# A change to a kernel

A Trainium2 kernel in raw Bass. Each change is traced through the code before it is run; then its result is given, and at the end why.

## The inputs

The reference program's inputs, by name, type and shape:

~~~text
x: float32 [6250, 96]
src: int32 [200000]
dst: int32 [200000]
edge_attr_32: float32 [200000, 32]
L0_gnn_W: float32 [96, 96]
L0_gnn_att_src: float32 [4, 24]
L0_gnn_att_dst: float32 [4, 24]
L0_gnn_gat_bias: float32 [96]
L0_gnn_proj_W: float32 [96, 96]
L0_gnn_proj_b: float32 [96]
L0_gnn_ln_g: float32 [96]
L0_gnn_ln_b: float32 [96]
L1_gnn_W1_msg: float32 [96, 96]
L1_gnn_W1_edge: float32 [32, 96]
L1_gnn_W1_root: float32 [96, 96]
L1_gnn_b1: float32 [96]
L1_gnn_W2_msg: float32 [96, 96]
L1_gnn_W2_edge: float32 [32, 96]
L1_gnn_W2_root: float32 [96, 96]
L1_gnn_b2: float32 [96]
L2_gnn_W1_l: float32 [96, 96]
L2_gnn_b1: float32 [96]
L2_gnn_W1_r: float32 [96, 96]
L2_gnn_W2_l: float32 [96, 96]
L2_gnn_b2: float32 [96]
L2_gnn_W2_r: float32 [96, 96]
L3_gnn_W1: float32 [96, 96]
L3_gnn_b1: float32 [96]
L3_gnn_W2: float32 [96, 96]
L3_gnn_b2: float32 [96]
L3_gnn_W3: float32 [96, 96]
L3_gnn_b3: float32 [96]
~~~

## The kernel

This version passes the check below. Parts that the changes do not touch are left out, as marked.

~~~python
from contextlib import ExitStack
import concourse.bass as bass
from concourse import mybir
P = 128
NODES = 6250
EDGES = 200000
DIM = 96
HEADS = 4
HDIM = DIM // HEADS
EDGE_DIM = 32
NB = -(-NODES // P)
NPAD = NB * P
LAST = NODES - (NB - 1) * P
GB = 7
NG = NB // GB
S = 8
T = -(-EDGES // (P * 2 * S)) * 2 * S
EPAD = P * T
ITERS = T // (2 * S)
SAMPLES = 7
RUN = T // SAMPLES
assert RUN * SAMPLES == T
HW = HDIM + 1
SW = HEADS * HW
W0 = SW + HEADS
BIG = 1e30
OUT_COLS = 256
CB = NB + 1
ROW = 64 * P
KC = 7
NK = NB // KC
CS = 4
ZEROED = 4
ZERO_ITERS = -(-2 * CB // ZEROED) + 1
BETWEEN = 8 * 2 * CS
FULL_ITERS = (T - BETWEEN - 2 * (ITERS - ZERO_ITERS)) // (2 * CS) - ITERS
COUNTING = [(0, 0, ZERO_ITERS, 0), (0, ZERO_ITERS, ITERS, 1), (1, 0, ITERS, CS),
            (2, 0, FULL_ITERS, CS), (2, FULL_ITERS, ITERS, 0)]
assert ZEROED * (ZERO_ITERS - 1) == 2 * CB
assert sum(2 * n * (end - start) for _, start, end, n in COUNTING) + BETWEEN == T
F32 = mybir.dt.float32
I32 = mybir.dt.int32
BF16 = mybir.dt.bfloat16
ALU = mybir.AluOpType
ACT = mybir.ActivationFunctionType
AX = mybir.AxisListType
ATT, PROJ, MAX1, MAX2, MEAN1, MEAN2, GCN1, GCN2, GCN3 = range(9)
PHASE_COLS = [W0 + HEADS, DIM] + [2 * DIM] * 4 + [DIM] * 3
PASS_OF_PHASE = {ATT: 0, MAX1: 1, MAX2: 2, MEAN1: 3, MEAN2: 4, GCN1: 5, GCN2: 6, GCN3: 7}
GATHER_PASSES = 3
MAX_PASSES = (1, 2)
def counted_before(part):
    earlier = COUNTING[:COUNTING.index(part)]
    return (sum(2 * n * (end - start) for _, start, end, n in earlier) + (BETWEEN if part[0] > 0 else 0),
            sum(end - start for _, start, end, n in earlier if n))
def out_group_base(phase, kind):
    n = 0
    for f in range(9):
        if f == phase and kind == "rows":
            return n
        n += NG
        if PASS_OF_PHASE.get(f, GATHER_PASSES) < GATHER_PASSES:
            if f == phase:
                return n
            n += NG
def build(nc, x, src, dst, dst_before, edge_attr, att_W, att_src, att_dst, gat_bias, proj_WT, proj_b, ln_g, ln_b,
          m1_msg, m1_edge, m1_root, m1_b, m2_msg, m2_edge, m2_root, m2_b,
          s1_l, s1_b, s1_r, s2_l, s2_b, s2_r, g1_W, g1_b, g2_W, g2_b, g3_W, g3_b, out):
    ctx = ExitStack()
    def sb(name, shape, dt=F32):
        return ctx.enter_context(nc.sbuf_tensor(name, shape, dt))
    def sem(name):
        return ctx.enter_context(nc.semaphore(name))
    table0 = nc.dram_tensor("table0", (NPAD, W0), F32, kind="Internal").ap()
    table = nc.dram_tensor("table", (NPAD, DIM), F32, kind="Internal").ap()
    hist0 = nc.dram_tensor("hist0", (EPAD, W0), F32, kind="Internal").ap()
    hist = nc.dram_tensor("hist", (EPAD, DIM), F32, kind="Internal").ap()
    counts16 = nc.dram_tensor("counts16", (CB * P, ROW), BF16, kind="Internal").ap()
    cells = nc.dram_tensor("cells", (P, T), I32, kind="Internal").ap()
    counts = nc.dram_tensor("counts", (CB * P, ROW), F32, kind="Internal").ap()
    ad_nodes = nc.dram_tensor("ad_nodes", (NPAD, HEADS), F32, kind="Internal").ap()
    ad_starts = nc.dram_tensor("ad_starts", (EPAD, HEADS), F32, kind="Internal").ap()
    last_row = nc.dram_tensor("last_row", (NPAD,), F32, kind="Internal").ap()
    start_row = nc.dram_tensor("start_row", (NPAD + 1,), F32, kind="Internal").ap()
    X = sb("X", [P, NB, DIM])
    CG = sb("CG", [P, 4 * S * W0 + NB * DIM])
    C = CG[:, 4 * S * W0:].rearrange("p (b w) -> p b w", w=DIM)
    TB = sb("TB", [P, NB * W0])
    TB0 = TB[:, :].rearrange("p (b w) -> p b w", w=W0)
    TBW = TB[:, 0:NB * DIM].rearrange("p (b w) -> p b w", w=DIM)
    EG = sb("EG", [P, NB * W0])
    EG0 = EG[:, :].rearrange("p (b w) -> p b w", w=W0)
    EGW = EG[:, 0:NB * DIM].rearrange("p (b w) -> p b w", w=DIM)
    ARENA = sb("ARENA", [P, T * HEADS])
    AD = ARENA[:, :].rearrange("p (t h) -> p t h", h=HEADS)
    ROWB = ARENA[:, 0:NPAD]
    R = ARENA[:, 0:NB * DIM].rearrange("p (b w) -> p b w", w=DIM)
    CQ = ARENA[:, 0:NB * W0].rearrange("p (b w) -> p b w", w=W0)
    SEL = sb("SEL", [P, NPAD])
    EDG = sb("EDG", [P, 4, T])
    SRC, CELL = EDG[:, 0, :].bitcast(I32), EDG[:, 3, :].bitcast(I32)
    same, reset = EDG[:, 1, :], EDG[:, 2, :]
    CNT = EDG[:, :, :].rearrange("p a t -> p (a t)").rearrange("p (c k m) -> p c k m", c=NK, k=KC)
    CNT16 = EDG[:, :, :].rearrange("p a t -> p (a t)").bitcast(BF16).rearrange("p (c m) -> p c m", c=NK)[
        :, :, 0:KC * P].rearrange("p c (k m) -> p c k m", k=KC)
    G = CG[:, 0:2 * S * W0].rearrange("p (s w) -> p s w", s=2)
    H = CG[:, 2 * S * W0:4 * S * W0].rearrange("p (s w) -> p s w", s=2)
    PARTS = CG[:, 0:NB * 3 * DIM // 2].bitcast(BF16).rearrange("p (b w) -> p b w", w=3 * DIM)
    MOST = CG[:, NB * 3 * DIM // 2:NB * 3 * DIM // 2 + KC * P].bitcast(BF16).rearrange("p (a m) -> p a m", a=2)
    SEL16 = SEL[:, 0:NPAD // 2].bitcast(BF16)
    Q_REST = SEL[:, NPAD // 2 + 512:NPAD // 2 + 512 + W0]
    Q_PARTS = SEL[:, NPAD // 2 + 640:NPAD // 2 + 640 + 3 * W0 // 2].bitcast(BF16).rearrange("p (a w) -> p a w", a=3)
    LEAD_SUM = SEL[:, NPAD // 2:NPAD // 2 + DIM]
    LEAD_REST = SEL[:, NPAD // 2 + DIM:NPAD // 2 + 2 * DIM]
    LEAD_PARTS = SEL[:, NPAD // 2 + 2 * DIM:NPAD // 2 + 2 * DIM + 3 * DIM // 2].bitcast(BF16)
    G0 = G[:, :, :].rearrange("p s (k w) -> p s k w", w=W0)
    H0 = H[:, :, :].rearrange("p s (k w) -> p s k w", w=W0)
    GW = G[:, :, 0:S * DIM].rearrange("p s (k w) -> p s k w", w=DIM)
    HWD = H[:, :, 0:S * DIM].rearrange("p s (k w) -> p s k w", w=DIM)
    EAZ = sb("EAZ", [P, 2 * S * P])
    EA = EAZ[0:EDGE_DIM, :].rearrange("p (s k m) -> p s k m", s=2, k=S)
    cidx = sb("cidx", [P, 2, CS], I32)
    between_cells = sb("between_cells", [P, 2 * CS], I32)
    count_one = sb("count_one", [P, 2], BF16)
    lead = sb("lead", [P, 1])
    chunk_f = sb("chunk_f", [P, 1])
    chunk_i = sb("chunk_i", [P, 1], I32)
    idx = sb("idx", [P, 2, S], I32)
    Zs = sb("Zs", [P, S, HEADS])
    Rm = sb("Rm", [P, S + 1, HEADS])
    EX = sb("EX", [P, 2, S, HEADS])
    WR = sb("WR", [DIM, 9, 2 * DIM])
    WE = sb("WE", [EDGE_DIM, 2, DIM])
    attv = sb("attv", [DIM, 2, DIM])
    attp = sb("attp", [DIM, 2, DIM])
    gbT = sb("gbT", [DIM, 1])
    rows = sb("rows", [P, 10, DIM])
    XTQ = sb("XTQ", [SW, 2 * GB * P])
    XT = XTQ[0:DIM, :].rearrange("k (j m) -> k j m", j=2)
    STG = sb("STG", [P, 2 * GB * DIM])
    most_all = sb("most_all", [P, 1])
    most_row = sb("most_row", [1, 1])
    large = sb("large", [1, 1], I32)
    ident = sb("ident", [P, P])
    ones = sb("ones", [P, P])
    onesrow = sb("onesrow", [P, W0])
    node_i = sb("node_i", [P, NB], I32)
    node_f = sb("node_f", [P, NB])
    bound_i = sb("bound_i", [P, 1], I32)
    ones_b = sb("ones_b", [P, 2], BF16)
    zeros_b = sb("zeros_b", [P, NB + 1], BF16)
    samples = sb("samples", [P, SAMPLES])
    run_f = sb("run_f", [P, NB])
    run_i = sb("run_i", [P, NB], I32)
    inner = sb("inner", [P, NB])
    all_edges = sb("all_edges", [1, 1])
# ... lines 157 to 172 left out
    nf = sb("nf", [P, NB])
    last_i = sb("last_i", [P, NB], I32)
    start_i = sb("start_i", [P, NB], I32)
    ADN = sb("ADN", [P, NB, HEADS])
    small_G = G[:, :, :].rearrange("p s w -> p (s w)")[:, 0:6 * NB * HEADS].rearrange("p (a b h) -> p a b h", a=6, h=HEADS)
    E3, zself, mx, rden = small_G[:, 0:3], small_G[:, 3], small_G[:, 4], small_G[:, 5]
    stat = sb("stat", [P, 2, NB])
    dst0 = sb("dst0", [P, 1], I32)
    F0 = sb("F0", [P, W0 + SW])
    QT = XTQ[:, 0:4 * P].rearrange("k (a m) -> k a m", a=4)
    Q = sb("Q", [P, W0])
    LEADS = EG[:, 0:T]
    COLF = EG[:, T:2 * T]
    COLI = EG[:, 2 * T:3 * T].bitcast(I32)
    NODE_IOTA = ARENA[:, 0:NPAD].bitcast(I32)
    DST = C[:, :, :].rearrange("p b d -> p (b d)")[:, 0:T].bitcast(I32)
    PREV = C[:, :, :].rearrange("p b d -> p (b d)")[:, T:2 * T].bitcast(I32)
    BEYOND = SEL[:, :].bitcast(BF16).rearrange("p (s n) -> p s n", s=2)
    RUNS = EG[:, 0:2 * GB * RUN].bitcast(I32).rearrange("p (s j r) -> p s j r", s=2, j=GB)
    BELOW = EG[:, 2 * GB * RUN:3 * GB * RUN].rearrange("p (j r) -> p j r", j=GB)
    psX = ctx.enter_context(nc.psum_tensor("psX", [P, 1024], F32))
    psO = ctx.enter_context(nc.psum_tensor("psO", [P, 2048], F32))
    psA = ctx.enter_context(nc.psum_tensor("psA", [P, 512], F32))
    psB = ctx.enter_context(nc.psum_tensor("psB", [P, 512], F32))
    OUTG = psO[:, 0:GB * OUT_COLS].rearrange("p (j c) -> p j c", c=OUT_COLS)
    ETERM = psO[:, :].rearrange("p (s b c) -> p s b c", s=2, b=2)
# ... lines 199 to 208 left out
    out_ready = sem("out_ready")
    out_used = sem("out_used")
    table_made = sem("table_made")
    table_stored = sem("table_stored")
    edges_loaded = sem("edges_loaded")
    beyond_ready = sem("beyond_ready")
    beyond_added = sem("beyond_added")
    runs_wanted = sem("runs_wanted")
    runs_loaded = [sem("runs_loaded0"), sem("runs_loaded1")]
    runs_read = sem("runs_read")
    starts_out = sem("starts_out")
    starts_stored = sem("starts_stored")
    ends_back = sem("ends_back")
    small_ready = sem("small_ready")
    small_done = sem("small_done")
    rows_out = sem("rows_out")
    ends_stored = sem("ends_stored")
    rowb_used = sem("rowb_used")
    rowb_loaded = sem("rowb_loaded")
    node_idx = sem("node_idx")
    zero_ready = sem("zero_ready")
    starts_zeroed = sem("starts_zeroed")
    ad_made = sem("ad_made")
    ad_stored = sem("ad_stored")
    ad_scattered = sem("ad_scattered")
    ad_loaded = sem("ad_loaded")
    ad_first = sem("ad_first")
    gathered = [sem("gathered0"), sem("gathered1")]
    counts_zeroed = sem("counts_zeroed")
    counted_edges = sem("counted_edges")
    between_ready = sem("between_ready")
    cells_ready = [sem("cells_ready0"), sem("cells_ready1")]
    piece_loaded = [sem(f"piece_loaded{c}") for c in range(NK)]
    pieces_used = sem("pieces_used")
    pieces_seen = sem("pieces_seen")
    cells_made = sem("cells_made")
    cells_stored = sem("cells_stored")
    recount_ready = sem("recount_ready")
    recount_cell = sem("recount_cell")
    recounted = sem("recounted")
    again_loaded = [sem(f"again_loaded{c}") for c in range(NK)]
    again_used = sem("again_used")
    again_summed = sem("again_summed")
    again_taken = sem("again_taken")
    again_step = sem("again_step")
    large_known = sem("large_known")
    rest_made = sem("rest_made")
    second_made = sem("second_made")
    parts_made = sem("parts_made")
    leads_ready = sem("leads_ready")
    sums_ready = [sem("sums_ready0"), sem("sums_ready1")]
    sums_used = [sem("sums_used0"), sem("sums_used1")]
    iota_wanted = sem("iota_wanted")
    iota_made = sem("iota_made")
    idx_ready = [sem("idx_ready0"), sem("idx_ready1")]
    rows_used = [sem("rows_used0"), sem("rows_used1")]
    block_done = [sem("block_done0"), sem("block_done1")]
    hist_stored = [sem("hist_stored0"), sem("hist_stored1")]
    ea_loaded = [sem("ea_loaded0"), sem("ea_loaded1")]
    eterm_ready = [sem("eterm_ready0"), sem("eterm_ready1")]
    exp_in = sem("exp_in")
# ... lines 270 to 274 left out
    turn = {e: sem(f"turn_{e}") for e in ("pe", "act", "dve", "pool", "sp")}
# ... lines 276 to 280 left out
    input_loads = [(X[:, 0:NB - 1, :], x[0:(NB - 1) * P, :].rearrange("(b p) d -> p b d", p=P)),
                   (X[0:LAST, NB - 1, :], x[(NB - 1) * P:NODES, :]),
                   (WR[:, 0, 0:SW].rearrange("k (h w) -> k h w", w=HW)[:, :, 0:HDIM],
                    att_W.rearrange("k (h w) -> k h w", w=HDIM)),
                   (attv[:, 0, :], att_src.rearrange("h k -> (h k)").partition_broadcast(DIM)),
# ... lines 286 to 295 left out
    ALL_LOADED = 16 * len(input_loads)
    edge_loads = [(DST, dst), (PREV, dst_before), (SRC[:, :], src)]
    EDGES_LOADED = 16 * len(edge_loads)
    @block.gpsimd
    def _(pool):
        nc.gpsimd.memset(ident[:, :], 0.0).then_inc(turn["pool"], 1)
        pool.wait_ge(turn["pool"], 1)
        nc.gpsimd.affine_select(out=ident[:, :], in_=ident[:, :], compare_op=ALU.not_equal, fill=1.0, base=0,
                                pattern=[[-1, P]], channel_multiplier=1).then_inc(consts_made, 1)
        nc.gpsimd.iota(NODE_IOTA, pattern=[[1, NPAD]], base=0, channel_multiplier=0).then_inc(consts_made, 1)
        nc.gpsimd.iota(node_i[:, :], pattern=[[P, NB]], base=0, channel_multiplier=1).then_inc(consts_made, 1)
        nc.gpsimd.iota(bound_i[:, :], pattern=[[0, 1]], base=T, channel_multiplier=T).then_inc(consts_made, 1)
        nc.gpsimd.iota(chunk_i[:, :], pattern=[[0, 1]], base=0, channel_multiplier=1).then_inc(consts_made, 1)
        pool.wait_ge(runs_wanted, 1)
        dst_runs = dst.rearrange("p (r c) -> (p r) c", c=RUN)
        for b in range(NB):
# ... lines 312 to 314 left out
            pool.indirect_dma_start(out=RUNS[:, g % 2, j, :], out_offset=None, in_=dst_runs,
                                    in_offset=bass.IndirectOffsetOnAxis(ap=run_i[:, b:b + 1], axis=0)
                                    ).then_inc(runs_loaded[g % 2], 16)
        pool.wait_ge(node_idx, 1)
        pool.wait_ge(ad_made, 1)
        pool.wait_ge(starts_zeroed, 16)
        for b in range(NB):
            pool.indirect_dma_start(out=ad_starts, out_offset=bass.IndirectOffsetOnAxis(ap=start_i[:, b:b + 1], axis=0),
                                    in_=ADN[:, b, :], in_offset=None,
                                    bounds_check=EPAD - 1, oob_is_err=False).then_inc(ad_scattered, 16)
        pool.wait_ge(ad_stored, 16)
        pool.wait_ge(ad_loaded, 16)
        pool.indirect_dma_start(out=AD[:, 0, :], out_offset=None, in_=ad_nodes,
                                in_offset=bass.IndirectOffsetOnAxis(ap=dst0[:, 0:1], axis=0)).then_inc(ad_first, 16)
        def second_and_third_parts(n):
            with pool.Fori(0, NG) as g:
                here = bass.ds(g * GB, GB)
                pool.wait_ge(rest_made, g + (n * NG + 1))
                pool.sem_inc(turn["pool"], 1)
                nc.gpsimd.tensor_copy(PARTS[:, here, DIM:2 * DIM], EGW[:, here, :]).then_inc(second_made, 1)
                pool.wait_ge(second_made, g + (n * NG + 1))
                pool.sem_inc(turn["pool"], 1)
                nc.gpsimd.tensor_tensor(PARTS[:, here, 2 * DIM:3 * DIM], EGW[:, here, :], PARTS[:, here, DIM:2 * DIM],
                                        ALU.subtract).then_inc(parts_made, 1)
        count_cells = counts16.rearrange("r (c o) -> (r c) o", o=1)
        def count_edges(column, cells):
            pool.indirect_dma_start(out=count_cells, out_offset=bass.IndirectOffsetOnAxis(ap=cells, axis=0),
                                    in_=count_one[:, column:column + 1], in_offset=None,
                                    compute_op=ALU.add).then_inc(counted_edges, 16)
        def gather_part(q, tab, width, first, end, counting, steps0, slots0):
            with pool.Fori(first, end) as i:
                for s in range(2):
                    if counting:
                        pool.wait_ge(cells_ready[s], i + (slots0 - first + 1))
                        pool.sem_inc(turn["pool"], 1)
                    pool.wait_ge(idx_ready[s], i + (q * ITERS + 1))
                    pool.sem_inc(turn["pool"], 1)
                    pool.wait_ge(rows_used[s], i + (q * ITERS + 1))
                    pool.sem_inc(turn["pool"], 1)
                    done = 0
                    for k in range(S):
                        pool.indirect_dma_start(
                            out=G[:, s, k * width:(k + 1) * width], out_offset=None, in_=tab,
                            in_offset=bass.IndirectOffsetOnAxis(ap=idx[:, s, k:k + 1], axis=0)).then_inc(
                                gathered[s], 16)
                        if counting and (k + 1) % (S // counting) == 0:
                            pool.wait_ge(counted_edges, i * (16 * 2 * counting)
                                         + 16 * (steps0 - first * 2 * counting + s * counting + done + 1))
                            pool.sem_inc(turn["pool"], 1)
                            count_edges(1, cidx[:, s, done:done + 1])
                            done += 1
        for q in range(GATHER_PASSES):
            tab = table0 if q == 0 else table
            rec = hist0 if q == 0 else hist
            width = W0 if q == 0 else DIM
            pool.wait_ge(table_stored, 16 * NG * (q + 1))
            for part in [c for c in COUNTING if c[0] == q]:
                _, first, end, counting = part
                steps0, slots0 = counted_before(part)
                if counting and steps0 == 0:
                    pool.wait_ge(counts_zeroed, 16 * 2 * CB)
                    pool.wait_ge(cells_ready[0], 1)
                    count_edges(0, cidx[:, 0, 0:1])
                gather_part(q, tab, width, first, end, counting, steps0, slots0)
            pool.wait_ge(hist_stored[0], 32 + 16 * ITERS * (q + 1))
            pool.wait_ge(hist_stored[1], 32 + 16 * ITERS * (q + 1))
            pool.wait_ge(end_free, q + 1)
            for b in range(NB):
                pool.indirect_dma_start(
                    out=EG[:, b * width:(b + 1) * width], out_offset=None, in_=rec,
                    in_offset=bass.IndirectOffsetOnAxis(ap=last_i[:, b:b + 1], axis=0)).then_inc(end_gathered[b // GB], 16)
            if q == 0:
                before = counted_before(COUNTING[2])[0] - BETWEEN
                with pool.Fori(0, BETWEEN // (2 * CS)) as i:
                    nc.gpsimd.tensor_copy(between_cells[:, :], CELL[:, bass.ds(i * (2 * CS) + before, 2 * CS)]
                                          ).then_inc(between_ready, 1)
                    pool.wait_ge(between_ready, i + 1)
                    pool.sem_inc(turn["pool"], 1)
                    for k in range(2 * CS):
                        pool.wait_ge(counted_edges, i * (16 * 2 * CS) + 16 * (before + k + 1))
                        pool.sem_inc(turn["pool"], 1)
                        count_edges(1, between_cells[:, k:k + 1])
                    pool.wait_ge(counted_edges, i * (16 * 2 * CS) + 16 * (before + 2 * CS + 1))
                    pool.sem_inc(turn["pool"], 1)
        pool.wait_ge(iota_wanted, 1)
        nc.gpsimd.iota(NODE_IOTA, pattern=[[1, NPAD]], base=0, channel_multiplier=0).then_inc(iota_made, 1)
        second_and_third_parts(0)
        pool.wait_ge(large_known, 1)
        flag = pool.value_load(large[0:1, 0:1], min_val=0, max_val=1)
        with pool.If(flag == 1):
            pool.wait_ge(recount_ready, 16 * (CB + 1))
            with pool.Fori(0, T) as t:
                nc.gpsimd.tensor_copy(cidx[:, 0, 0:1], CELL[:, bass.ds(t, 1)]).then_inc(recount_cell, 1)
                pool.wait_ge(recount_cell, t + 1)
                pool.sem_inc(turn["pool"], 1)
                pool.indirect_dma_start(out=counts.rearrange("r (c o) -> (r c) o", o=1),
                                        out_offset=bass.IndirectOffsetOnAxis(ap=cidx[:, 0, 0:1], axis=0),
                                        in_=ones[:, 0:1], in_offset=None, compute_op=ALU.add).then_inc(recounted, 16)
                pool.wait_ge(recounted, t * 16 + 16)
                pool.sem_inc(turn["pool"], 1)
        for n in range(1, 8 - GATHER_PASSES):
            second_and_third_parts(n)
    @block.sync
    def _(sp):
        for a, b in edge_loads:
            sp.dma_start(a, b).then_inc(edges_loaded, 16)
        sp.wait_ge(pads_zeroed, 1)
        for a, b in input_loads:
            sp.dma_start(a, b).then_inc(inputs_loaded, 16)
        sp.wait_ge(filled, 1)
        hv0 = hist0.rearrange("(p t) w -> p (t w)", p=P)
        hv = hist.rearrange("(p t) w -> p (t w)", p=P)
        for s in range(2):
            sp.dma_start(hv0[:, s * S * W0:(s + 1) * S * W0], H[:, s, :]).then_inc(hist_stored[s], 16)
            sp.dma_start(hv[:, s * S * DIM:(s + 1) * S * DIM], H[:, s, 0:S * DIM]).then_inc(hist_stored[s], 16)
        sp.wait_ge(zero_ready, 1)
        sp.dma_start(ad_starts.rearrange("(p a t) h -> p a (t h)", p=P, a=NK),
                     EAZ[:, 0:KC * P].unsqueeze(1).broadcast_to([P, NK, KC * P])).then_inc(starts_zeroed, 16)
        sp.dma_start(start_row[NPAD:NPAD + 1].rearrange("(a b) -> a b", b=1), all_edges[:, :]).then_inc(starts_stored, 16)
        ea = edge_attr
        def store_table(q):
            tab = (table0 if q == 0 else table).rearrange("(b p) w -> p b w", p=P)
            tv = TB0 if q == 0 else TBW
            with sp.Fori(0, NG) as g:
                sp.wait_ge(table_made, g + (q * NG + 1))
                sp.dma_start(tab[:, bass.ds(g * GB, GB), :], tv[:, bass.ds(g * GB, GB), :]).then_inc(table_stored, 16)
        def edge_pass(q):
            rec = hv0 if q == 0 else hv
            width = W0 if q == 0 else DIM
            if q in MAX_PASSES:
                sp.wait_ge(counts_zeroed, 16 * 2 * CB)
                for s in range(2):
                    if q == MAX_PASSES[1]:
                        sp.wait_ge(eterm_ready[s], ITERS)
                    sp.dma_start(EA[:, s, :, :], ea[:, s * S:(s + 1) * S, :]).then_inc(ea_loaded[s], 16)
            def store(i, s):
                sp.wait_ge(block_done[s], i + (q * ITERS + 1))
                sp.dma_start(rec[:, bass.ds(i * (2 * S * width) + s * S * width, S * width)],
                             H[:, s, 0:S * width]).then_inc(hist_stored[s], 16)
            if q in MAX_PASSES:
                n0 = MAX_PASSES.index(q) * ITERS
                with sp.Fori(0, ITERS - 1) as i:
                    for s in range(2):
                        store(i, s)
                        sp.wait_ge(eterm_ready[s], i + (n0 + 1))
                        sp.dma_start(EA[:, s, :, :], ea[:, bass.ds(i * (2 * S) + (s * S + 2 * S), S), :]).then_inc(ea_loaded[s], 16)
                for s in range(2):
                    sp.wait_ge(block_done[s], (q + 1) * ITERS)
                    sp.dma_start(rec[:, (T - 2 * S + s * S) * width:(T - 2 * S + s * S + S) * width],
                                 H[:, s, 0:S * width]).then_inc(hist_stored[s], 16)
            else:
                with sp.Fori(0, ITERS) as i:
                    for s in range(2):
                        store(i, s)
# ... lines 469 to 471 left out
        sp.wait_ge(starts_out, 1)
        sp.dma_start(start_row[0:NPAD].rearrange("(a b) -> a b", b=P), starts[:, :]).then_inc(starts_stored, 16)
        sp.wait_ge(starts_stored, 32)
        sp.dma_start(ends[:, :], start_row[1:NPAD + 1].rearrange("(a b) -> a b", b=P)).then_inc(ends_back, 16)
        sp.wait_ge(rows_out, 1)
        sp.dma_start(last_row.rearrange("(a b) -> a b", b=P), lastf[:, :]).then_inc(ends_stored, 16)
        sp.wait_ge(ends_stored, 16)
        sp.dma_start(ROWB, last_row[0:NPAD].partition_broadcast(P)).then_inc(rowb_loaded, 16)
        sp.wait_ge(rowb_used, 1)
        sp.dma_start(ROWB, start_row[0:NPAD].partition_broadcast(P)).then_inc(rowb_loaded, 16)
        sp.wait_ge(rowb_used, 2)
        sp.wait_ge(ad_scattered, 16 * NB)
        sp.dma_start(ARENA[:, :], ad_starts.rearrange("(p t) h -> p (t h)", p=P)).then_inc(ad_loaded, 16)
        sp.wait_ge(cells_made, 1)
        sp.dma_start(cells, CELL).then_inc(cells_stored, 16)
        for q in range(GATHER_PASSES):
            if q > 0:
                store_table(q)
            edge_pass(q)
        sp.wait_ge(counted_edges, 16 * (T + 1))
        sp.wait_ge(rows_ready, MEAN1 * NG)
        blocks = counts.rearrange("(b p) c -> b p c", p=P)
# ... lines 494 to 513 left out
        with sp.If(flag == 1):
            sp.wait_ge(cells_stored, 16)
            sp.dma_start(CELL, cells).then_inc(recount_ready, 16)
            with sp.Fori(0, CB) as b:
                sp.dma_start(blocks[bass.ds(b, 1), :, 0:NB * P].rearrange("a p (k c) -> (a p) k c", k=NK),
                             EAZ[:, 0:KC * P].unsqueeze(1).broadcast_to([P, NK, KC * P])).then_inc(recount_ready, 16)
            sp.wait_ge(recounted, 16 * T)
            with sp.Fori(0, CB) as b:
# ... lines 522 to 538 left out
    def _(pe):
# ... lines 540 to 542 left out
            def transpose_group(g, j):
                pe.wait_ge(staged, g + (f * NG + 1))
                pe.sem_inc(turn["pe"], 1)
                for k in range(GB):
                    mm = pe.transpose(psX[0:DIM, k * P:(k + 1) * P],
                                      STG[:, (j * GB + k) * DIM:(j * GB + k + 1) * DIM], ident[:, :])
                mm.then_inc(transposed, 1)
            def multiply_group(g, j):
                pe.wait_ge(out_used, g + (base + 1))
                pe.sem_inc(turn["pe"], 1)
                for k in range(GB):
                    mm = pe.matmul(OUTG[:, k, 0:cols], XT[:, j, k * P:(k + 1) * P], WR[:, f, 0:cols], start=True, stop=True)
                mm.then_inc(out_ready, 1)
# ... lines 556 to 564 left out
        def edge_terms(q):
            n0 = MAX_PASSES.index(q) * ITERS
            pe.wait_ge(out_used, out_group_base({1: MAX1, 2: MAX2}[q], "carry") + 1)
            with pe.Fori(0, ITERS) as i:
                for s in range(2):
                    pe.wait_ge(ea_loaded[s], i * 16 + 16 * (n0 + 1))
                    pe.sem_inc(turn["pe"], 1)
                    pe.wait_ge(rows_used[s], i + (q * ITERS + 1))
                    pe.sem_inc(turn["pe"], 1)
                    for k in range(S):
# ... lines 575 to 636 left out
            def wait_small():
                small[0] += 1
                pe.wait_ge(small_ready, small[0])
# ... lines 640 to 664 left out
        def add_sample(j, last):
            for b in range(NB):
                mm = pe.matmul(psA[:, b:b + 1], BEYOND[:, j, b * P:(b + 1) * P], ones_b[:, 0:1], start=False, stop=last,
                               skip_group_check=True)
            mm.then_inc(beyond_added, 1)
# ... lines 670 to 719 left out
    def _(act):
# ... lines 721 to 723 left out
            def stage(g):
                if f > 0:
                    act.wait_ge(rows_ready, (f - 1) * NG + g + 1)
                    act.sem_inc(turn["act"], 1)
                if g >= 2:
                    act.wait_ge(transposed, f * NG + g - 1)
                nc.scalar.copy(STG[:, g % 2 * GB * DIM:(g % 2 + 1) * GB * DIM].rearrange("p (j d) -> p j d", d=DIM),
                               rowsrc[:, g * GB:(g + 1) * GB, :]).then_inc(staged, 1)
# ... lines 732 to 748 left out
        def load_pieces(n, exact16):
# ... lines 750 to 752 left out
            if n == 0:
                act.wait_ge(counted_edges, 16 * (T + 1))
                act.wait_ge(rows_ready, MEAN1 * NG)
            with act.Fori(0, CB) as b:
# ... lines 757 to 763 left out
        def zero_counts(rows64):
            act.dma_start(counts16[rows64, 0:NB * P].rearrange("p (a c) -> p a c", a=NK),
                          EAZ[0:64, 0:KC * P // 2].bitcast(BF16).unsqueeze(1).broadcast_to([64, NK, KC * P])).then_inc(counts_zeroed, 16)
        def next_cells(count, steps, s):
            nc.scalar.copy(cidx[:, s, 0:count], CELL[:, steps]).then_inc(cells_ready[s], 1)
        counted_last = [0]
        def edge_pass(q):
            def weights(i, s):
                act.wait_ge(exp_in, i * 2 + (s + 1))
                nc.scalar.activation(EX[:, :, :, :], EX[:, :, :, :], ACT.Exp).then_inc(exp_done, 1)
            def next_indices(i, s, steps):
                act.wait_ge(gathered[s], i * (16 * S) + 16 * S * (q * ITERS + 1))
                act.sem_inc(turn["act"], 1)
                nc.scalar.copy(idx[:, s, :], SRC[:, steps]).then_inc(idx_ready[s], 1)
            for part in [c for c in COUNTING if c[0] == q]:
                _, first, end, counting = part
                steps0, _ = counted_before(part)
                if counting:
                    for s in range(2):
                        if steps0:
                            act.wait_ge(counted_edges, 16 * (steps0 - (1 - s) * counted_last[0] + 1))
                            act.sem_inc(turn["act"], 1)
                        next_cells(counting, slice(steps0 + s * counting, steps0 + (s + 1) * counting), s)
                    counted_last[0] = counting
                with act.Fori(first, end - 1) as i:
# ... lines 789 to 791 left out
                    for s in range(2):
# ... lines 793 to 795 left out
                        if counting:
                            act.wait_ge(counted_edges, i * (16 * 2 * counting)
                                        + 16 * (steps0 - first * 2 * counting + (s + 1) * counting + 1))
                            act.sem_inc(turn["act"], 1)
# ... lines 800 to 809 left out
        def exp(ap):
            exps[0] += 1
            act.wait_ge(exp_in, exps[0])
            nc.scalar.activation(ap, ap, ACT.Exp).then_inc(exp_done, 1)
        roots = [0]
        def root(ap):
            roots[0] += 1
            act.wait_ge(sqrt_in, roots[0])
            nc.scalar.activation(ap, ap, ACT.Sqrt).then_inc(sqrt_done, 1)
# ... lines 819 to 850 left out
    def _(dve):
        steps = [0, 0]
        def link(ins, behind=0):
            steps[0] += 1
            ins.then_inc(dve_step, 1)
            dve.wait_ge(dve_step, steps[1] + (steps[0] - behind))
        def per(v, n, w):
            return v.unsqueeze(2).broadcast_to([P, n, w])
        def row(j, n):
            return rows[:, j:j + 1, :].broadcast_to([P, n, DIM])
        tt = nc.vector.tensor_tensor
        ts = nc.vector.tensor_scalar
        stt = nc.vector.scalar_tensor_tensor
# ... lines 864 to 910 left out
        SPLIT_LINKS = 2
        PROJ_LINKS = 7
        def split(here, g):
            n0 = steps[0]
            steps[1] = g * SPLIT_LINKS
            rest = EGW[:, here, :]
            link(nc.vector.tensor_copy(PARTS[:, here, 0:DIM], TBW[:, here, :]))
            link(tt(rest, TBW[:, here, :], PARTS[:, here, 0:DIM], ALU.subtract))
            dve.sem_inc(rest_made, 1)
            steps[0] = n0
        def center(V, tmp, here):
            link(nc.vector.reduce_sum(stat[:, 0, here], V, AX.X))
            link(ts(stat[:, 0, here], stat[:, 0, here], 1.0 / DIM, None, ALU.mult))
            link(tt(V, V, stat[:, 0, here].unsqueeze(2).broadcast_to([P, GB, DIM]), ALU.subtract))
            link(tt(tmp, V, V, ALU.mult))
            link(nc.vector.reduce_sum(stat[:, 1, here], tmp, AX.X))
# ... lines 927 to 952 left out
        def node_rows(f):
            with dve.Fori(0, NG) as g:
                take_rows(f, g, bass.ds(g * GB, GB))
            if f in (MEAN1, MEAN2, GCN1, GCN2, GCN3):
                steps[0] += SPLIT_LINKS * NG
                steps[1] = 0
            if f == PROJ:
                steps[0] += PROJ_LINKS * NG
                steps[1] = 0
            rows_taken(f)
        def rows_taken(f):
            if f in PASS_OF_PHASE:
                dve.wait_ge(table_made, (PASS_OF_PHASE[f] + 1) * NG)
            dve.wait_ge(out_used, out_group_base(f, "rows") + NG + 1)
        for g in range(NG):
            here = slice(g * GB, (g + 1) * GB)
            dve.wait_ge(out_ready, g + 1)
            tt(TB0[:, here, :], OUTG[:, :, 0:W0], onesrow[:, :].unsqueeze(1).broadcast_to([P, GB, W0]),
               ALU.add).then_inc(table_made, 1)
            ts(ADN[:, here, :], OUTG[:, :, W0:W0 + HEADS], 1.0, None, ALU.mult).then_inc(out_used, 1)
            dve.wait_ge(runs_loaded[g % 2], 16 * GB * (g // 2 + 1))
            link(tt(BELOW, RUNS[:, g % 2, :, :], node_f[:, here].unsqueeze(2).broadcast_to([P, GB, RUN]), ALU.is_lt))
# ... lines 975 to 1003 left out
        link(nc.vector.tensor_tensor_scan(out=LEADS, data0=same[:, :], data1=same[:, :], initial=1.0,
                                          op0=ALU.mult, op1=ALU.mult))
        link(nc.vector.tensor_copy(lead[:, :], DST[:, 0:1]))
        link(stt(lead[:, :], lead[:, :], 1.0, same[:, 0:1], ALU.add, ALU.mult))
        link(ts(lead[:, :], lead[:, :], -1.0, None, ALU.add))
        link(nc.vector.memset(same[:, 0:1], 0.0))
        link(ts(reset[:, :], same[:, :], -1.0, BIG, ALU.add, ALU.mult))
        dve.wait_ge(rowb_loaded, 16)
        link(ts(SEL16, ROWB, bound[:, 0:1], None, ALU.is_ge))
        link(stt(SEL16, ROWB, bound[:, 1:2], SEL16, ALU.is_lt, ALU.mult))
        dve.sem_inc(rowb_used, 1)
        link(ts(vpen[:, :], valid[:, :], -1.0, BIG, ALU.add, ALU.mult))
# ... lines 1016 to 1025 left out
        dve.wait_ge(rowb_loaded, 32)
        link(stt(SEL16, ROWB, bound[:, 0:1], SEL16, ALU.is_lt, ALU.mult))
        dve.sem_inc(rowb_used, 1)
        dve.sem_inc(small_ready, 1)
# ... lines 1030 to 1032 left out
        link(ts(COLI, COLF, float(P), None, ALU.add))
        link(ts(CELL, COLI, 7, 20, ALU.logical_shift_right, ALU.logical_shift_left))
        link(ts(COLI, COLI, P - 1, None, ALU.bitwise_and))
        link(tt(CELL, CELL, COLI, ALU.bitwise_or))
        link(ts(COLI, SRC, P - 1, 13, ALU.bitwise_and, ALU.logical_shift_left))
        link(tt(CELL, CELL, COLI, ALU.bitwise_or))
        link(ts(COLI, SRC, (64 - 1) * P, None, ALU.bitwise_and))
        link(tt(CELL, CELL, COLI, ALU.bitwise_or))
        dve.sem_inc(cells_made, 1)
        dve.wait_ge(small_done, 4)
        link(ts(cpen[:, :], psB[:, 0:NB], -1.0, BIG, ALU.add, ALU.mult))
        small = [4, 4]
        def small_sent():
            small[0] += 1
            dve.sem_inc(small_ready, 1)
        def small_got():
            small[1] += 1
            dve.wait_ge(small_done, small[1])
        dve.wait_ge(ad_first, 16)
        for h in range(HEADS):
            link(nc.vector.tensor_tensor_scan(out=AD[:, :, h], data0=same[:, :], data1=AD[:, :, h], initial=0.0,
                                              op0=ALU.mult, op1=ALU.add))
        def prev_state(view, s, k, w):
            return view[:, s, k - 1, 0:w] if k else view[:, 1 - s, S - 1, 0:w]
        def attention_pass():
            base = steps[0]
            with dve.Fori(0, ITERS) as i:
                for s in range(2):
                    here = bass.ds(i * (2 * S) + s * S, S)
                    steps[1] = i * (2 * ATT_LINKS)
                    dve.wait_ge(gathered[s], i * (16 * S) + 16 * S)
                    dve.sem_inc(turn["dve"], 1)
                    link(tt(Zs[:, :, :], G0[:, s, :, SW:W0], AD[:, here, :], ALU.add))
                    link(stt(Zs[:, :, :], Zs[:, :, :], 0.2, Zs[:, :, :], ALU.mult, ALU.max))
                    for h in range(HEADS):
                        link(nc.vector.tensor_tensor_scan(out=Rm[:, 1:S + 1, h], data0=reset[:, here], data1=Zs[:, :, h],
                                                          initial=Rm[:, 0:1, h], op0=ALU.add, op1=ALU.max),
                             behind=0 if h == HEADS - 1 else h + 1)
                    link(tt(EX[:, 0, :, :], Rm[:, 0:S, :], reset[:, here].unsqueeze(2).broadcast_to([P, S, HEADS]), ALU.add))
                    link(tt(EX[:, 0, :, :], EX[:, 0, :, :], Rm[:, 1:S + 1, :], ALU.subtract))
                    link(tt(EX[:, 1, :, :], Zs[:, :, :], Rm[:, 1:S + 1, :], ALU.subtract))
                    dve.sem_inc(exp_in, 1)
                    dve.wait_ge(hist_stored[s], i * 16 + 32)
                    link(nc.vector.tensor_copy(H0[:, s, :, SW:W0], Rm[:, 1:S + 1, :]))
                    link(nc.vector.tensor_copy(Rm[:, 0, :], Rm[:, S, :]))
                    dve.wait_ge(exp_done, i * 2 + (s + 1))
                    link(tt(H0[:, s, :, 0:SW].rearrange("p k (h w) -> p k h w", w=HW),
                            G0[:, s, :, 0:SW].rearrange("p k (h w) -> p k h w", w=HW),
                            EX[:, 1, :, :].unsqueeze(3).broadcast_to([P, S, HEADS, HW]), ALU.mult))
                    dve.sem_inc(rows_used[s], 1)
                    for k in range(S):
                        for h in range(HEADS):
                            head = slice(h * HW, (h + 1) * HW)
                            link(stt(H0[:, s, k, head], prev_state(H0, s, k, SW)[:, head], EX[:, 0, k, h:h + 1],
                                     H0[:, s, k, head], ALU.mult, ALU.add),
                                 behind=0 if (k, h) == (S - 1, HEADS - 1) else HEADS - 1)
                    dve.sem_inc(block_done[s], 1)
                assert steps[0] - base == 2 * ATT_LINKS
            steps[0] = base + 2 * ATT_LINKS * ITERS
            steps[1] = 0
        ATT_LINKS = 2 + HEADS + 3 + 2 + 1 + 4 * S
        def running_pass(q):
            base = steps[0]
            links = S + 2
            with dve.Fori(0, ITERS) as i:
                for s in range(2):
                    steps[1] = i * (2 * links)
                    dve.wait_ge(gathered[s], i * (16 * S) + 16 * S * (q * ITERS + 1))
                    dve.sem_inc(turn["dve"], 1)
                    dve.wait_ge(hist_stored[s], i * 16 + 16 * (q * ITERS + 2))
                    dve.sem_inc(turn["dve"], 1)
                    dve.wait_ge(eterm_ready[s], i + (MAX_PASSES.index(q) * ITERS + 1))
                    for h in range(2):
                        ks = slice(4 * h, 4 * h + 4)
                        link(tt(HWD[:, s, ks, :], GW[:, s, ks, :],
                                ETERM[:, s, h, 0:4 * DIM].rearrange("p (k w) -> p k w", w=DIM), ALU.add))
                    dve.sem_inc(rows_used[s], 1)
                    for k in range(S):
                        link(stt(HWD[:, s, k, :], prev_state(HWD, s, k, DIM), reset[:, bass.ds(i * (2 * S) + (s * S + k), 1)],
                                 HWD[:, s, k, :], ALU.add, ALU.max))
                    dve.sem_inc(block_done[s], 1)
                assert steps[0] - base == 2 * links
            steps[0] = base + 2 * links * ITERS
            steps[1] = 0
        def split_carries(w):
            link(nc.vector.tensor_copy(Q_PARTS[:, 0, 0:w], Q[:, 0:w]))
            link(tt(Q_REST[:, 0:w], Q[:, 0:w], Q_PARTS[:, 0, 0:w], ALU.subtract))
            link(nc.vector.tensor_copy(Q_PARTS[:, 1, 0:w], Q_REST[:, 0:w]))
            link(tt(Q_PARTS[:, 2, 0:w], Q_REST[:, 0:w], Q_PARTS[:, 1, 0:w], ALU.subtract))
        def carries(f, q):
            base = out_group_base(f, "carry")
            if q == 0:
                link(nc.vector.tensor_copy(F0[:, 0:SW], H0[:, 1, S - 1, 0:SW]))
                link(nc.vector.tensor_copy(F0[:, W0:W0 + SW].rearrange("p (h w) -> p h w", w=HW),
                                           H0[:, 1, S - 1, SW:W0].unsqueeze(2).broadcast_to([P, HEADS, HW])))
                small_sent()
                small_got()
# ... lines 1130 to 1135 left out
                dve.sem_inc(exp_in, 2)
                dve.wait_ge(exp_done, 2 * ITERS + 2)
                link(tt(QT[:, 3, :], QT[:, 3, :], psA[0:SW, 0:P], ALU.mult))
                link(nc.vector.tensor_tensor_scan(out=QT[:, 2, :], data0=QT[:, 1, :], data1=QT[:, 3, :],
# ... lines 1140 to 1142 left out
                link(nc.vector.tensor_copy(Q[:, 0:SW], psB[:, 0:SW]))
                link(nc.vector.tensor_copy(Q[:, SW:W0], psB[:, P:P + SW:HW]))
                split_carries(W0)
                small_sent()
# ... lines 1147 to 1156 left out
            start = steps[0]
            with dve.Fori(0, NG) as g:
                steps[1] = g
                here = bass.ds(g * GB, GB)
                dve.wait_ge(out_ready, g + (base + 1))
                dve.sem_inc(turn["dve"], 1)
                if q == 0:
                    link(ts(CQ[:, here, :], OUTG[:, :, 0:W0], 1.0, None, ALU.mult))
                else:
                    link(tt(C[:, here, :], OUTG[:, :, 0:DIM],
                            cpen[:, here].unsqueeze(2).broadcast_to([P, GB, DIM]), ALU.add))
                dve.sem_inc(out_used, 1)
            steps[0] = start + (steps[0] - start) * NG
            steps[1] = 0
        def finish_maxima(f, q, g):
            here = slice(g * GB, (g + 1) * GB)
            part = EGW[:, here, :]
            dve.wait_ge(end_gathered[g], 16 * GB * (q + 1))
            link(tt(part, part, C[:, here, :], ALU.max))
            link(tt(part, part, per(valid[:, here], GB, DIM), ALU.mult))
            link(tt(part, part, R[:, here, :], ALU.add))
# ... lines 1178 to 1200 left out
        def sum_of_parts(ps, into):
            return nc.vector.reduce_sum(into, ps[:, 0:3 * DIM].rearrange("p (a w) -> p w a", w=DIM), AX.X)
        def split_leads():
            link(nc.vector.tensor_copy(LEAD_PARTS[:, 0:DIM], LEAD_SUM))
            link(tt(LEAD_REST, LEAD_SUM, LEAD_PARTS[:, 0:DIM], ALU.subtract))
            link(nc.vector.tensor_copy(LEAD_PARTS[:, DIM:2 * DIM], LEAD_REST))
            link(tt(LEAD_PARTS[:, 2 * DIM:3 * DIM], LEAD_REST, LEAD_PARTS[:, DIM:2 * DIM], ALU.subtract))
        def sum_by_counts(f, n):
# ... lines 1209 to 1243 left out
            if n == 0:
# ... lines 1245 to 1254 left out
                with dve.If(flag == 1):
# ... lines 1256 to 1275 left out
                    AGAIN_LINKS = 5
                    def again(ins, count):
                        ins.then_inc(again_step, 1)
                        dve.wait_ge(again_step, count)
# ... lines 1280 to 1282 left out
        def inverse_deviations():
            link(ts(stat[:, 1, :], stat[:, 1, :], 1.0 / DIM, 1e-5, ALU.mult, ALU.add))
            roots[0] += 1
            dve.sem_inc(sqrt_in, 1)
            dve.wait_ge(sqrt_done, roots[0])
            link(nc.vector.reciprocal(stat[:, 1, :], stat[:, 1, :]))
        def scale_x():
            inverse_deviations()
            for g in range(NG):
                here = slice(g * GB, (g + 1) * GB)
                link(tt(X[:, here, :], X[:, here, :], per(stat[:, 1, here], GB, DIM), ALU.mult))
                dve.sem_inc(rows_ready, 1)
# ... lines 1295 to 1300 left out
        for g in range(NG):
# ... lines 1302 to 1309 left out
            dve.sem_inc(exp_in, 1)
            dve.wait_ge(exp_done, 2 * ITERS + 3 + g)
            for j, V in enumerate((EG0, CQ, TB0)):
                Vh = V[:, here, 0:SW].rearrange("p b (h w) -> p b h w", w=HW)
# ... lines 1314 to 1360 left out
_INS = ["x", "src", "dst", "dst_before", "edge_attr", "L0_gnn_W", "L0_gnn_att_src", "L0_gnn_att_dst",
# ... lines 1362 to 1366 left out
def kernel(**inputs):
# ... lines 1368 to 1385 left out
    for name in _INS:
        a = _np.ascontiguousarray(laid[name])
        arrays[f"in_{name}"] = a
        args.append(nc.dram_tensor(f"in_{name}", a.shape, _mybir.dt.from_np(a.dtype), kind="ExternalInput").ap())
    args.append(nc.dram_tensor("out_0", (NODES, DIM), F32, kind="ExternalOutput").ap())
# ... lines 1391 to 1394 left out
~~~

## The check

Each version is built for the chip and then run in the instruction-level simulator with its race detector on. The run must end, and the outputs must be finite and agree with the reference within bounds. A version can fail by a data race, a semaphore race, a deadlock, NaN or inf, wrong values, a read of memory that it has not written, or a refusal by the build. The simulator fills memory that was never written with NaN and refuses most reads of bytes that still belong to an earlier tile. The race detector takes semaphore waits and drains, with what follows from them, as order. Queue order serves between TensorE's matmuls and transposes, except in the row-tile case below; on another engine it does not order a compute instruction's write after an earlier compute instruction's read, whatever the distance. It also counts as data races, when nothing orders them, two engines on one PSUM bank and 32-partition quadrant, reads included; two matmuls from different row tiles of one tiling mode into one bank and quadrant; and two Pool instructions in which different Q7 cores both read or both write the same 16 partitions, the cores being counted from each operand's start partition. A wait on an engine's compute instruction covers its earlier compute instructions. Most reads of SBUF or PSUM bytes last written under another tensor's name are refused, padding included.

## Change 1, to the kernel above

~~~diff
--- before.py
+++ after.py
@@ -32,12 +32,11 @@
 CS = 4
 ZEROED = 4
 ZERO_ITERS = -(-2 * CB // ZEROED) + 1
-BETWEEN = 8 * 2 * CS
-FULL_ITERS = (T - BETWEEN - 2 * (ITERS - ZERO_ITERS)) // (2 * CS) - ITERS
-COUNTING = [(0, 0, ZERO_ITERS, 0), (0, ZERO_ITERS, ITERS, 1), (1, 0, ITERS, CS),
+FULL_ITERS = T // (2 * CS) - (ITERS - ZERO_ITERS) - ITERS
+COUNTING = [(0, 0, ZERO_ITERS, 0), (0, ZERO_ITERS, ITERS, CS), (1, 0, ITERS, CS),
             (2, 0, FULL_ITERS, CS), (2, FULL_ITERS, ITERS, 0)]
 assert ZEROED * (ZERO_ITERS - 1) == 2 * CB
-assert sum(2 * n * (end - start) for _, start, end, n in COUNTING) + BETWEEN == T
+assert sum(2 * n * (end - start) for _, start, end, n in COUNTING) == T
 F32 = mybir.dt.float32
 I32 = mybir.dt.int32
 BF16 = mybir.dt.bfloat16
@@ -51,7 +50,7 @@
 MAX_PASSES = (1, 2)
 def counted_before(part):
     earlier = COUNTING[:COUNTING.index(part)]
-    return (sum(2 * n * (end - start) for _, start, end, n in earlier) + (BETWEEN if part[0] > 0 else 0),
+    return (sum(2 * n * (end - start) for _, start, end, n in earlier),
             sum(end - start for _, start, end, n in earlier if n))
 def out_group_base(phase, kind):
     n = 0
@@ -120,7 +119,7 @@
     EAZ = sb("EAZ", [P, 2 * S * P])
     EA = EAZ[0:EDGE_DIM, :].rearrange("p (s k m) -> p s k m", s=2, k=S)
     cidx = sb("cidx", [P, 2, CS], I32)
-    between_cells = sb("between_cells", [P, 2 * CS], I32)
+    scaled_state = SEL[:, NPAD // 2 + 1024:NPAD // 2 + 1024 + SW]
     count_one = sb("count_one", [P, 2], BF16)
     lead = sb("lead", [P, 1])
     chunk_f = sb("chunk_f", [P, 1])
@@ -236,7 +235,6 @@
     gathered = [sem("gathered0"), sem("gathered1")]
     counts_zeroed = sem("counts_zeroed")
     counted_edges = sem("counted_edges")
-    between_ready = sem("between_ready")
     cells_ready = [sem("cells_ready0"), sem("cells_ready1")]
     piece_loaded = [sem(f"piece_loaded{c}") for c in range(NK)]
     pieces_used = sem("pieces_used")
@@ -383,19 +381,6 @@
                 pool.indirect_dma_start(
                     out=EG[:, b * width:(b + 1) * width], out_offset=None, in_=rec,
                     in_offset=bass.IndirectOffsetOnAxis(ap=last_i[:, b:b + 1], axis=0)).then_inc(end_gathered[b // GB], 16)
-            if q == 0:
-                before = counted_before(COUNTING[2])[0] - BETWEEN
-                with pool.Fori(0, BETWEEN // (2 * CS)) as i:
-                    nc.gpsimd.tensor_copy(between_cells[:, :], CELL[:, bass.ds(i * (2 * CS) + before, 2 * CS)]
-                                          ).then_inc(between_ready, 1)
-                    pool.wait_ge(between_ready, i + 1)
-                    pool.sem_inc(turn["pool"], 1)
-                    for k in range(2 * CS):
-                        pool.wait_ge(counted_edges, i * (16 * 2 * CS) + 16 * (before + k + 1))
-                        pool.sem_inc(turn["pool"], 1)
-                        count_edges(1, between_cells[:, k:k + 1])
-                    pool.wait_ge(counted_edges, i * (16 * 2 * CS) + 16 * (before + 2 * CS + 1))
-                    pool.sem_inc(turn["pool"], 1)
         pool.wait_ge(iota_wanted, 1)
         nc.gpsimd.iota(NODE_IOTA, pattern=[[1, NPAD]], base=0, channel_multiplier=0).then_inc(iota_made, 1)
         second_and_third_parts(0)
@@ -1081,16 +1066,15 @@
                             EX[:, 1, :, :].unsqueeze(3).broadcast_to([P, S, HEADS, HW]), ALU.mult))
                     dve.sem_inc(rows_used[s], 1)
                     for k in range(S):
-                        for h in range(HEADS):
-                            head = slice(h * HW, (h + 1) * HW)
-                            link(stt(H0[:, s, k, head], prev_state(H0, s, k, SW)[:, head], EX[:, 0, k, h:h + 1],
-                                     H0[:, s, k, head], ALU.mult, ALU.add),
-                                 behind=0 if (k, h) == (S - 1, HEADS - 1) else HEADS - 1)
+                        link(tt(scaled_state[:, :].rearrange("p (h w) -> p h w", w=HW),
+                                prev_state(H0, s, k, SW).rearrange("p (h w) -> p h w", w=HW),
+                                EX[:, 0, k, :].unsqueeze(2).broadcast_to([P, HEADS, HW]), ALU.mult))
+                        link(tt(H0[:, s, k, 0:SW], H0[:, s, k, 0:SW], scaled_state[:, :], ALU.add))
                     dve.sem_inc(block_done[s], 1)
                 assert steps[0] - base == 2 * ATT_LINKS
             steps[0] = base + 2 * ATT_LINKS * ITERS
             steps[1] = 0
-        ATT_LINKS = 2 + HEADS + 3 + 2 + 1 + 4 * S
+        ATT_LINKS = 2 + HEADS + 3 + 2 + 1 + 2 * S
         def running_pass(q):
             base = steps[0]
             links = S + 2
~~~

### Trace

1. The diff, in order.
   - Constants: `BETWEEN` is dropped, `FULL_ITERS` is recomputed, and the second part of pass 0 counts `CS` per slot instead of 1. The assert is adapted.
   - `counted_before`: the `BETWEEN` term is dropped.
   - `between_cells` is removed. `scaled_state` is a new view of `SEL`, `SW` columns from `NPAD // 2 + 1024`.
   - Semaphore `between_ready` is removed.
   - Pool: the counting loop after pass 0's end gathers is removed.
   - Attention: 4 `stt` per k become two `tt` through `scaled_state`, every `link` with behind=0. `ATT_LINKS` has 2·S in place of 4·S.

2. Constants. NB = 49, NPAD = 6272, T = 1568, ITERS = 98, CB = 50, ZERO_ITERS = 26. `FULL_ITERS` = 196 − 72 − 98 = 26. The sum is 8·72 + 8·98 + 8·26 = 576 + 784 + 208 = 1568 = T, so the assert holds. `counted_before` gives (0, 0), (576, 72) and (1360, 170) for the three counting parts.

3. Pool in pass 0, part (0, 26, 98, 4). `count_edges(0, cidx[:, 0, 0:1])` goes first, after `counts_zeroed` 1600 and `cells_ready[0]` 1, and leaves `counted_edges` at 16. At i=26, s=0 the cells wait is 26 + (0−26+1) = 1. `S // counting` = 2, so counts follow k = 1, 3, 5, 7 with done 0..3, inside `cidx`'s CS = 4 columns. The waits are 26·128 + 16·(−208+0+done+1) = 16, 32, 48, 64. For s=1 they are 80 to 128. At i=60, s=0, done=0: 16·(272+1), exactly the 272 earlier counts and the zero one. At i=97, s=1, done=3: 16·(568+4+3+1) = 16·576, and this count brings 16·577. Each add waits for the full count of the previous one, as the Trainium skill's DMA page asks for accumulating DMAs on the same bytes.

4. Can ACT overwrite `cidx` under a pending count? In the loop ACT waits for `i * (16 * 2 * counting) + 16 * (steps0 - first * 2 * counting + (s + 1) * counting + 1)`. At i=26, s=0 this is 16·5, after all four counts of slot 0; for s=1 it is 16·9. The `next_cells` that follows is in lines left out; the printed wait and the initial slices `steps0 + s * counting` use `counting` generally. Prologue plus iterations 26..96 give 1 + 71 = 72 signals per slot, and Pool at i=97 needs 97 − 25 = 72.

5. Pass 1's start without the removed block. ACT waits for 16·(576−4+1) = 16·573 for s=0, reached after slot 0 of i=97, and 16·577 for s=1, reached after slot 1. Both are fed by counts already issued in pass 0, so there is no cycle. `counted_last` is 4, matching the slots used. Pool then needs `cells_ready` at 0 + 72 + 1 = 73, the first signal of the new part, and `counted_edges` 16·577. Every increment is issued after a wait on the one before, so no wait can be met by a different set of increments.

6. Pass 2. steps0 = 1360: ACT waits for 16·1357 and 16·1361. Pool's first cells wait is 171 = 72 + 98 + 1. The last count, at i=25, s=1, done=3, waits for 16·(1360+200+4+3+1) = 16·1568 and yields 16·1569. Consumers wait for `16 * (T + 1)` = 16·1569. That agrees.

7. Do other waits go with the removed Pool block? It waited on `between_ready` and `counted_edges` only, and the printed consumers of `counted_edges` are recomputed above. Its read of CELL disappears. CELL's last reader is ACT, whose signal precedes the final counts, and those precede the loads into the aliased `CNT`.

8. Could pass 0 deadlock with denser counting? Pool's count in slot s needs cells already signalled and the previous count, and it stands behind the slot's `idx_ready[s]` and `rows_used[s]` waits. ACT's wait for slot s is satisfied in Pool's same slot of the same iteration. DVE needs `gathered[s]`; from k = 2 on its gathers stand behind waits for earlier counts, which are already issued. `rows_used` comes after EX is ready, and the counts that ACT waits for are ones that Pool reaches without needing that block's rows. No cycle shows in printed lines; ACT lines 789–795 and 800–809 are left out.

9. `scaled_state` placement. Columns 3136+1024 = 4160 to 4260 lie inside 6272. `SEL16` is 0..3136, the LEAD views end at 3472, `Q_REST` is 3648..3752 and `Q_PARTS` is 3776..3932. None overlaps. `BEYOND` slot 1 covers 3136..6272, and PE reads it in `add_sample`. Is that read finished? DVE passes `dve.wait_ge(small_done, 4)` before attention, and a wait on PE covers its earlier instructions; the small steps consume data derived from the samples (their PE lines are partly left out). The underlying name is `SEL` for all views, and the first `tt` writes all 100 columns before the second reads them.

10. Operands. `scaled_state` as p (h w) is [P, 4, 25]. `prev_state(H0, s, k, SW)` is [P, 100], rearranged the same way. `EX[:, 0, k, :]` is [P, 4], unsqueezed and broadcast to [P, 4, 25]. All are fp32 SBUF from partition 0, so both SBUF inputs start in one quadrant. Arithmetic: H_k + H_{k−1}·EX, the same recurrence per head, including the ones column.

11. Order on DVE. The Trainium skill's VectorE page says a DRAIN does not make same-engine read-after-write safe. Each `tt` is in a `link` with behind=0, waiting for its own increment. Thus the product is complete before the add, the add completes before the next k overwrites `scaled_state` or reads H_k, and the last add completes before `block_done[s]`. For s=0, k=0 the previous state is `H0[:, 1, 7]`, finished in the prior slot; a storing DMA only reads it. Its overwrite waits on `hist_stored[1]`.

12. Link count per slot: 2 + 4 + 3 + 2 + 1 + 16 = 28 = `ATT_LINKS`. Two slots give 56, the assert holds, and `steps[1] = i * 56` matches the increments. At i=1 the first link waits for base + 56 + 1. After the loop steps[0] is base + 56·98. The scans' `behind=h + 1` is untouched, and its final one waits for all. EX is rewritten only after the linked reads.

13. Forecast. No fault appears. The riskiest new access is `scaled_state` over the old `BEYOND` slot 1, closed by `dve.wait_ge(small_done, 4)`, then by the per-step `link`. The residual risk is in left-out ACT lines that might assume the old count of 1, or a left-out user of upper `SEL`. The version is expected to pass.

Verdict before the run: it passes the check (chance of passing: 88 in 100).

### Result

The version passed the check. It also gave the right result on a Trainium2 chip.

## Why change 1 passed

A near version was refused by the build:

~~~text
AssertionError: ran out of SBUF while allocating tensor Q (dt.float32[128, 104]); need 416B, have 272B (base=229072, top=229344)
  line 1375, in kernel: build(nc, *args)
  line 182, in build: Q = sb("Q", [P, W0])
  line 70, in sb: return ctx.enter_context(nc.sbuf_tensor(name, shape, dt))
~~~

From that version to this one:

~~~diff
--- before.py
+++ after.py
@@ -120,5 +120,5 @@
     EA = EAZ[0:EDGE_DIM, :].rearrange("p (s k m) -> p s k m", s=2, k=S)
     cidx = sb("cidx", [P, 2, CS], I32)
-    scaled_state = sb("scaled_state", [P, SW])
+    scaled_state = SEL[:, NPAD // 2 + 1024:NPAD // 2 + 1024 + SW]
     count_one = sb("count_one", [P, 2], BF16)
     lead = sb("lead", [P, 1])
~~~

The easiest place to break is the new temporary for the attention recurrence. `scaled_state` needs SW = 100 fp32 columns, 400 bytes per partition, and the kernel has almost no SBUF left. The near version gave it its own buffer, `sb("scaled_state", [P, SW])`, and the build stopped at `Q`: 416 bytes needed, 272 left, so 144 short. The only differing line now reads `SEL[:, NPAD // 2 + 1024:NPAD // 2 + 1024 + SW]`, which allocates nothing. Taking the 400 bytes back leaves at least 672 before `Q`, and 416 fit. The rule, that all live `sb` buffers must fit under the printed top, comes from the message.

The borrowed columns must also be idle. They are 4160 to 4260 of 6272. `SEL16` ends at 3136, the LEAD views at 3472, `Q_REST` at 3752 and `Q_PARTS` at 3932. Of the printed views, only the second half of `BEYOND` (3136 to 6272) covers them. PE reads it before attention, and DVE first passes `dve.wait_ge(small_done, 4)`; the PE side of that chain is partly left out, so this closing is likely rather than shown.

Inside the pass, each `tt` sits in a `link` with behind=0, so product, add and next overwrite are ordered. The Trainium skill's VectorE page says the DRAIN alone does not make such a read-after-write safe.

The trace in hindsight. Steps 9 and 11 decided it: idle columns of `SEL`, then a full wait after each `tt`. Step 9 never asked why a view was used, so the SBUF limit that refused the near version went unnoticed.

Step 7 is false in "CELL's last reader is ACT": in the recount branch Pool reads `CELL[:, bass.ds(t, 1)]`, after SP reloads it with `sp.dma_start(CELL, cells)`. The outcome does not depend on it.

The other numbers recount correctly, among them 28 links per slot and 56 per iteration. Steps 4 and 8 rested on left-out ACT lines, and step 9 on left-out PE lines. The passing run settles those doubts for the checked input; the recount branch is not shown to have run.

To carry over. When a change adds a temporary to a kernel with nearly full SBUF, check whether it allocates bytes or reuses a view. For a view, list every other view over those columns and find the wait after their last reader.
